# Release tracking for the down-projection weight and hidden rings in the FFN block pipeline

A Trainium2 kernel in raw Bass for eight cores, reviewed for correctness before it was run.

## The reference

~~~python
import numpy as np
import jax
import jax.numpy as jnp
def _softmax(x, axis=-1):
    return jax.nn.softmax(x, axis=axis)
def _gelu(x):
    return jax.nn.gelu(x, approximate=True)
def _silu(x):
    return jax.nn.silu(x)
def _sigmoid(x):
    return jax.nn.sigmoid(x)
def _layernorm(x, axis=-1, eps=1e-5):
    m = jnp.mean(x, axis=axis, keepdims=True)
    v = jnp.var(x, axis=axis, keepdims=True)
    return (x - m) / jnp.sqrt(v + eps)
def _scatter_add(tgt, idx, src, axis=0):
    return tgt.at[idx].add(src)
def _segment_sum(src, seg, n):
    return jax.ops.segment_sum(src, seg, n)
kernel_name = 'mk_sandwich_d1_jaxref_2048_5f0d7f'
def setup_inputs(seed: int = 0):
    np.random.seed(seed)
    _w = jnp.asarray
    def _L0_attn_setup():
        import jax, jax.numpy as jnp
        import numpy as np
        import math
        D = 256
        N = 2048
        B = 8
        N_PLUS_1 = 2048
        key = jax.random.key(seed)
        k1, k2, k3, k4, k5 = jax.random.split(key, 5)
        scale = 1.0 / math.sqrt(D)
        return {'Z_in': jax.random.normal(k1, (B, D + 1, N), dtype=jnp.float32), 'A_l': jax.random.normal(k2, (D, D), dtype=jnp.float32) * scale, 'r_l': jax.random.normal(k3, (1,), dtype=jnp.float32), 'B_l': jax.random.normal(k4, (D, D), dtype=jnp.float32) * scale, 'C_l': jax.random.normal(k5, (D, D), dtype=jnp.float32) * scale}
    _L0_attn_in = _L0_attn_setup()
    def _L0_ffn_setup():
        import jax, jax.numpy as jnp
        import numpy as np
        HIDDEN = 2048
        INTER = 5632
        B, S = (2, 2048)
        def _ternary(key, shape):
            return jax.random.randint(key, shape, -1, 2).astype(jnp.float32)
        key = jax.random.key(seed)
        ks = jax.random.split(key, 7)
        x = jax.random.normal(ks[0], (B, S, HIDDEN), dtype=jnp.float32)
        gate_w = _ternary(ks[1], (INTER, HIDDEN))
        up_w = _ternary(ks[2], (INTER, HIDDEN))
        down_w = _ternary(ks[3], (HIDDEN, INTER))
        gate_s = jax.random.uniform(ks[4], (INTER,), minval=0.01, maxval=0.1, dtype=jnp.float32)
        up_s = jax.random.uniform(ks[5], (INTER,), minval=0.01, maxval=0.1, dtype=jnp.float32)
        down_s = jax.random.uniform(ks[6], (HIDDEN,), minval=0.01, maxval=0.1, dtype=jnp.float32)
        return {'x': x, 'gate_w': gate_w, 'up_w': up_w, 'down_w': down_w, 'gate_s': gate_s, 'up_s': up_s, 'down_s': down_s}
    _L0_ffn_in = _L0_ffn_setup()
    _d = {
        "L0_attn_Z_in": _L0_attn_in["Z_in"],
        "L0_attn_A_l": _L0_attn_in["A_l"],
        "L0_attn_r_l": _L0_attn_in["r_l"],
        "L0_attn_B_l": _L0_attn_in["B_l"],
        "L0_attn_C_l": _L0_attn_in["C_l"],
        "L0_ffn_gate_w": _L0_ffn_in["gate_w"],
        "L0_ffn_up_w": _L0_ffn_in["up_w"],
        "L0_ffn_down_w": _L0_ffn_in["down_w"],
        "L0_ffn_gate_s": _L0_ffn_in["gate_s"],
        "L0_ffn_up_s": _L0_ffn_in["up_s"],
        "L0_ffn_down_s": _L0_ffn_in["down_s"],
    }
    _x0 = _d["L0_attn_Z_in"]
    _d["L0_attn_Z_in"] = jax.random.normal(jax.random.fold_in(jax.random.key(seed), 1), (4, 2048, 2048), dtype=_x0.dtype)
    del _x0
    return _d
def reference(L0_attn_Z_in, L0_attn_A_l, L0_attn_r_l, L0_attn_B_l, L0_attn_C_l, L0_ffn_gate_w, L0_ffn_up_w, L0_ffn_down_w, L0_ffn_gate_s, L0_ffn_up_s, L0_ffn_down_s):
    def _L0_attn_ref(Z_in, A_l, r_l, B_l, C_l):
        import jax, jax.numpy as jnp
        import numpy as np
        import math
        D = 256
        N = 2048
        B = 8
        N_PLUS_1 = 2048
        X = Z_in[:, :D, :]
        Y = Z_in[:, D:, :]
        U = jnp.einsum('ij,bjn->bin', B_l, X)
        W = jnp.einsum('ij,bjn->bin', C_l, X)
        scores = jnp.einsum('bdn,bdm->bnm', U, W)
        att = jax.nn.relu(scores)
        att = att.at[:, N_PLUS_1 - 1, N_PLUS_1 - 1].set(0.0)
        X_att = jnp.einsum('bdn,bnm->bdm', X, att)
        X_out = X + jnp.einsum('ij,bjm->bim', A_l, X_att)
        Y_out = Y + r_l * jnp.einsum('bdn,bnm->bdm', Y, att)
        return jnp.concatenate([X_out, Y_out], axis=1)
    def _L0_ffn_ref(x, gate_w, up_w, down_w, gate_s, up_s, down_s):
        import jax, jax.numpy as jnp
        import numpy as np
        HIDDEN = 2048
        INTER = 5632
        B, S = (2, 2048)
        def _ternary(key, shape):
            return jax.random.randint(key, shape, -1, 2).astype(jnp.float32)
        b, s, h = x.shape
        xf = x.reshape(b * s, h)
        g = jnp.einsum('th,ih->ti', xf, gate_w) * gate_s
        u = jnp.einsum('th,ih->ti', xf, up_w) * up_s
        hdn = jax.nn.silu(g) * u
        out = jnp.einsum('ti,hi->th', hdn, down_w) * down_s
        return out.reshape(b, s, -1)
    x = L0_attn_Z_in
    x = x + _layernorm(_L0_attn_ref(_layernorm(x, axis=-1), L0_attn_A_l, L0_attn_r_l, L0_attn_B_l, L0_attn_C_l), axis=-1)
    x = x + _layernorm(_L0_ffn_ref(_layernorm(x, axis=-1), L0_ffn_gate_w, L0_ffn_up_w, L0_ffn_down_w, L0_ffn_gate_s, L0_ffn_up_s, L0_ffn_down_s), axis=-1)
    return x
~~~

## The kernel before

This version failed with a data race:

~~~text
RaceCondition: Single-core race (core 0)
READ(dwb) without proper synchronization with prior op WRITE(dwb) that updates d0 to 32, but this READ only waited on d0 >= 16. The prior op is SDMA packets on SWDGE queue 0 (qPoolDynamic) engines 0,1,2,3,4,5,6,7,8,9,10,11,12,13,14,15 (#19 on engine 0).
Prior Instruction I-172 :  PL DMACopy out=[dt.bfloat16@dwb_set:[[16384, 128], [1, 2048]]] in=[dt.float32@dw_set+2097152:[[2048, 128], [1, 2048]]] queue=qPoolDynamic mode=Copy oob_is_err=True cce_op=AluOpType.bypass single_packet=False ant_dge_precooked=False  update:S[d0]+=16
Current Instruction I-3452 :  PE Matmult out=[dt.float32@ps_set:[[4096, 128], [1, 512]]] in=[dt.bfloat16@dwb_set:[[16384, 128], [1, 512]], dt.bfloat16@hdn_set+256:[[12288, 128], [1, 128]]] start_tensor_calc=True stop_tensor_calc=False tile_size=(128, 128) tile_position=(0, 0) 
~~~

~~~python
from contextlib import ExitStack
import numpy as np
import ml_dtypes
import concourse.bass as bass
import concourse.mybir as mybir
from concourse.bass_utils import run_bass_kernel_spmd
F32 = mybir.dt.float32
BF16 = mybir.dt.bfloat16
AF = mybir.ActivationFunctionType
ALU = mybir.AluOpType
AX = mybir.AxisListType
P = 128
D = 2048
R = 1024
DT = R // P
NT = D // P
MQ = 512
NQ = D // MQ
J = 256
II = 5632
IT = II // P
HT = D // P
EPS = 1e-5
ORD = [2, 3, 0, 1, 4, 5, 6, 7]
BLKS = [4] * 9 + [8]
BASE = [sum(BLKS[:b]) for b in range(len(BLKS))]
NB = len(BLKS)
WS = 6
HS = 12
DS = 8
C_RL, C_MK, C_OM, C_LM, C_GS, C_US = 0, 1, 9, 17, 18, 62
C_N = 106
ENGS = ("sync", "gpsimd", "scalar", "vector", "tensor")
OWN = {"scalar": "AC", "vector": "DV", "tensor": "PE"}
class Prog:
    def __init__(self, nc, es):
        self.nc, self.es = nc, es
        self.sems, self.count = {}, {}
        self.lists = {e: [] for e in ENGS}
    def bump(self, name, n):
        if name not in self.sems:
            self.sems[name] = self.es.enter_context(self.nc.semaphore(name))
            self.count[name] = 0
        self.count[name] += n
        return (name, self.count[name])
    def put(self, eng, fn, after=(), sem=None, n=1):
        tok = self.bump(sem, n) if sem else None
        self.lists[eng].append((tuple(after), fn, sem, n))
        return tok
    def pe(self, fn, after=(), sig=True):
        return self.put("tensor", fn, after, "PE" if sig else None)
    def dv(self, fn, after=()):
        return self.put("vector", fn, after, "DV")
    def ac(self, fn, after=()):
        return self.put("scalar", fn, after, "AC")
    def dma(self, eng, sem, out, in_, after=()):
        return self.put(eng, lambda e: e.dma_start(out, in_), after, sem, 16)
    def emit(self):
        with self.nc.Block() as blk:
            for ename in ENGS:
                def body(eng, ename=ename):
                    seen = {}
                    for after, fn, sem, n in self.lists[ename]:
                        for tok in after:
                            if tok is None:
                                continue
                            s, v = tok
                            if v > seen.get(s, 0):
                                eng.wait_ge(self.sems[s], v)
                                seen[s] = v
                        if fn is None:
                            continue
                        ins = fn(eng)
                        if sem is not None:
                            ins.then_inc(self.sems[sem], n)
                blk_fn = {"sync": blk.sync, "gpsimd": blk.gpsimd,
                          "scalar": blk.scalar, "vector": blk.vector,
                          "tensor": blk.tensor}[ename]
                blk_fn(body)
def build_nc():
    nc = bass.Bass("TRN2", target_bir_lowering=False)
    t_x = nc.dram_tensor("x", [R, D], F32, kind="ExternalInput")
    t_xtop = nc.dram_tensor("xtop", [J, D], F32, kind="ExternalInput")
    t_bc = nc.dram_tensor("bc", [P, 3, 2, J], F32, kind="ExternalInput")
    t_cpk = nc.dram_tensor("cpk", [P, C_N], F32, kind="ExternalInput")
    t_idm = nc.dram_tensor("idm", [P, 2, P], BF16, kind="ExternalInput")
    t_gu = nc.dram_tensor("gu", [IT, P, 2, D], F32, kind="ExternalInput")
    t_dw = nc.dram_tensor("dw", [II, D], F32, kind="ExternalInput")
    t_ds = nc.dram_tensor("dsr", [P, D], F32, kind="ExternalInput")
    t_y = nc.dram_tensor("y", [R, D], F32, kind="ExternalOutput")
    t_sp = nc.dram_tensor("x1sp", [R, D], F32, kind="Internal")
    es = ExitStack()
    pg = Prog(nc, es)
    glob = ExitStack()
    def sb(name, shape, dtype=F32, stack=glob):
        return stack.enter_context(nc.sbuf_tensor(name, shape, dtype))
    cpk = sb("cpks", [P, C_N])
    idm = sb("idms", [P, 2, P], BF16)
    eps_c = sb("eps_c", [P, 1])
    warm = sb("warm", [P, 1])
    bnx = sb("bnx", [P, 2, 4, 6])
    mvx = sb("mvx", [P, 2, 2])
    lnx = sb("lnx", [P, 2])
    rx = sb("rx", [P, 2])
    bn6 = sb("bn6", [P, 4, 6])
    mv1 = sb("mv1", [P, DT, 2])
    nmu1 = sb("nmu1", [P, DT])
    e1 = sb("e1", [P, DT])
    lnt1 = sb("lnt1", [P, DT])
    sd1 = sb("sd1", [P, DT])
    sS = sb("sS", [P, DT])
    nacc = sb("nacc", [P, DT, NQ])
    sq1 = sb("sq1", [P, DT, 2])
    m1s = sb("m1s", [P, DT])
    q1s = sb("q1s", [P, DT])
    va = sb("va", [P, DT])
    lnA = sb("lnA", [P, DT])
    rN = sb("rN", [P, DT])
    cN = sb("cN", [P, DT])
    s2a = sb("s2a", [P, DT])
    q2a = sb("q2a", [P, DT])
    vb = sb("vb", [P, DT])
    lnB = sb("lnB", [P, DT])
    r2 = sb("r2", [P, DT])
    ng2 = sb("ng2", [P, DT])
    wsum = sb("wsum", [P, DT])
    wsq = sb("wsq", [P, DT])
    vw = sb("vw", [P, DT])
    lnW = sb("lnW", [P, DT])
    rW = sb("rW", [P, DT])
    bW = sb("bW", [P, DT])
    def views(size, *groups):
        out = []
        for group in groups:
            with ExitStack() as s:
                out.append([sb(n, sh, dt, s) for n, sh, dt in group])
        sb(f"hold{nc.sbuf_base}", [P, size // 4])
        return out
    ((lnfT,), (bcb, amixb, gT, _, Xn, V)) = views(
        32768,
        [("lnfT", [P, 2, HT, MQ], BF16)],
        [("bcb", [P, 2, 2, J], BF16), ("amixb", [P, 2, J], BF16),
         ("gT", [P, 2, J], BF16), ("padA", [P, 12288 // 4], F32),
         ("Xn", [P, 2, D], BF16), ("V", [P, 2, D], BF16)])
    ((att,), (acc,)) = views(
        65536, [("att", [P, NT, D], BF16)], [("acc", [P, DT, D], F32)])
    ((xT,), (dwb,)) = views(
        32768, [("xT", [P, DT, NT, P], BF16)], [("dwb", [P, DS, D], BF16)])
    ((_, xr), (wr,), (x1r,)) = views(
        49152,
        [("padB", [P, 16384 // 4], F32), ("xr", [P, 4, D], F32)],
        [("wr", [P, WS, 2, D], BF16)],
        [("x1r", [P, WS, D], F32)])
    ((vp, lc, pc), (stg,), (hdn, sg)) = views(
        28672,
        [("vp", [P, 2, D], F32), ("lc", [P, 2, D], BF16),
         ("pc", [P, D], BF16)],
        [("stg", [P, 3, 2, J], F32)],
        [("hdn", [P, HS, R], BF16), ("sg", [P, 2, MQ], BF16)])
    dsB = x1r[:, 2, :]
    psum = ExitStack()
    ps = psum.enter_context(nc.psum_tensor("ps", [P, 8, MQ], F32))
    def bank16(b):
        return ps[:, b, :].bitcast(BF16)
    T0B, SB, TRB = (0, 1, 2, 3), (4, 5), (6, 7)
    tok_bank = {b: () for b in range(8)}
    xtop_ld = {}
    for half in range(2):
        hs = slice(half * R, (half + 1) * R)
        for jt in range(2):
            xtop_ld[(jt, half)] = pg.dma(
                "sync", f"xt{jt}{half}", xr[:, 2 + jt, hs],
                t_xtop.ap()[jt * P:(jt + 1) * P, hs])
    bc_ld = pg.dma("scalar", "bc", stg[:, :, :, :], t_bc.ap())
    idm_ld = pg.dma("scalar", "idm", idm[:, :, :], t_idm.ap())
    cpk_ld = pg.dma("scalar", "cpk", cpk[:, :], t_cpk.ap())
    x_ld, spill, lnf_done, x1_tok = {}, {}, {}, {}
    xslot = [i % 4 for i in range(DT)]
    def load_x(i, after=()):
        dt = ORD[i]
        x_ld[i] = pg.dma("sync", f"xl{xslot[i]}", xr[:, xslot[i], :],
                         t_x.ap()[dt * P:(dt + 1) * P, :], after)
    load_x(0)
    load_x(1)
    eps_t = pg.dv(lambda e: e.memset(eps_c[:, :], EPS))
    pg.ac(lambda e: e.activation(warm[:, :], eps_c[:, :], AF.Ln,
                                 bias=eps_c[:, :]), [eps_t])
    bc_t = pg.ac(lambda e: e.copy(bcb[:, :, :, :], stg[:, 0:2, :, :]), [bc_ld])
    amx_t = pg.ac(lambda e: e.copy(amixb[:, :, :], stg[:, 2, :, :]), [bc_ld])
    g_t = []
    for kt in range(2):
        for it in range(2):
            t = pg.pe(lambda e, kt=kt, it=it: e.matmul(
                ps[:, TRB[kt], 0:J], bcb[:, 1, it, kt * P:(kt + 1) * P],
                bcb[:, 0, it, :], start=(it == 0), stop=(it == 1)),
                [bc_t], sig=(it == 1))
        g_t.append(pg.ac(lambda e, kt=kt: e.copy(
            gT[:, kt, :], ps[:, TRB[kt], 0:J]), [t]))
        tok_bank[TRB[kt]] = (g_t[-1],)
    for half in range(2):
        for jt in range(2):
            for c in (2 * half, 2 * half + 1):
                t = pg.dv(lambda e, jt=jt, c=c: e.bn_stats(
                    bnx[:, jt, c, :], xr[:, 2 + jt, c * MQ:(c + 1) * MQ]),
                    [xtop_ld[(jt, half)]])
    for jt in range(2):
        t = pg.dv(lambda e, jt=jt: e.bn_aggr(
            mvx[:, jt, :], bnx[:, jt, :, :].rearrange("p a b -> p (a b)")),
            [t])
    t = pg.ac(lambda e: e.activation(lnx[:, :], mvx[:, :, 1], AF.Ln,
                                     bias=eps_c[:, :]), [t])
    t = pg.ac(lambda e: e.activation(rx[:, :], lnx[:, :], AF.Exp,
                                     scale=-0.5), [t])
    xn_t = {}
    for half in range(2):
        hs = slice(half * R, (half + 1) * R)
        for jt in range(2):
            xn_t[(jt, half)] = pg.dv(lambda e, jt=jt, hs=hs: e.tensor_scalar(
                Xn[:, jt, hs], xr[:, 2 + jt, hs], mvx[:, jt, 0:1],
                rx[:, jt:jt + 1], ALU.subtract, ALU.mult), [t])
    load_x(2, [xn_t[(1, 1)]])
    load_x(3, [xn_t[(1, 1)]])
    st_tok, cast_tok, s_tok, e1_tok = {}, {}, {}, {}
    xT_t, pc_free = {}, []
    def prep_stats(i):
        dt, sl = ORD[i], xslot[i]
        for c in range(4):
            t = pg.dv(lambda e, c=c: e.bn_stats(
                bn6[:, c, :], xr[:, sl, c * MQ:(c + 1) * MQ]),
                [x_ld[i], st_tok.get(i - 1)])
        t = pg.dv(lambda e: e.bn_aggr(
            mv1[:, dt, :], bn6[:, :, :].rearrange("p a b -> p (a b)")), [t])
        st_tok[i] = t
        nm = pg.dv(lambda e: e.tensor_scalar_mul(
            nmu1[:, dt:dt + 1], mv1[:, dt, 0:1], -1.0), [t])
        e1_tok[i] = pg.dv(lambda e: e.tensor_scalar(
            e1[:, dt:dt + 1], mv1[:, dt, 1:2], EPS, EPS, ALU.add, ALU.mult),
            [t])
        return nm
    def prep_scale(i):
        dt = ORD[i]
        rl = cpk[:, C_RL:C_RL + 1]
        if dt < 2:
            a = pg.ac(lambda e: e.activation(
                lnt1[:, dt:dt + 1], mv1[:, dt, 1:2], AF.Ln, bias=eps_c[:, :]),
                [st_tok[i]])
            a = pg.ac(lambda e: e.activation(
                sd1[:, dt:dt + 1], lnt1[:, dt:dt + 1], AF.Exp, scale=0.5), [a])
            d = pg.dv(lambda e: e.tensor_tensor(
                sS[:, dt:dt + 1], sd1[:, dt:dt + 1],
                cpk[:, C_OM + dt:C_OM + dt + 1], ALU.mult), [a, cpk_ld])
            s_tok[i] = pg.dv(lambda e: e.scalar_tensor_tensor(
                sS[:, dt:dt + 1], cpk[:, C_MK + dt:C_MK + dt + 1], rl,
                sS[:, dt:dt + 1], ALU.mult, ALU.add), [d])
        else:
            s_tok[i] = pg.dv(lambda e: e.tensor_tensor(
                sS[:, dt:dt + 1], cpk[:, C_MK + dt:C_MK + dt + 1], rl,
                ALU.mult), [cpk_ld])
    def prep_cast(i, nm):
        dt, sl = ORD[i], xslot[i]
        cast_tok[i] = pg.ac(lambda e: e.activation(
            pc[:, :], xr[:, sl, :], AF.Identity, bias=nmu1[:, dt:dt + 1]),
            [nm, *pc_free])
    def evict(eng, out, in_, after):
        if eng == "scalar":
            return pg.ac(lambda e: e.copy(out, in_), after)
        return pg.dv(lambda e: e.tensor_copy(out, in_), after)
    def prep_tr(i):
        dt = ORD[i]
        outs = []
        if dt >= 2:
            for g in range(2):
                bk = TRB[g]
                for k in range(8):
                    nt = g * 8 + k
                    t = pg.pe(lambda e, bk=bk, k=k, nt=nt: e.transpose(
                        bank16(bk)[:, k * P:(k + 1) * P],
                        pc[:, nt * P:(nt + 1) * P], idm[:, 0, :]),
                        [cast_tok[i], idm_ld, *tok_bank[bk]] if k == 0 else (),
                        sig=(k == 7))
                ev = evict(("scalar", "vector")[g],
                           xT[:, dt, g * 8:g * 8 + 8, :],
                           bank16(bk).rearrange("p (k c) -> p k c", c=P), [t])
                tok_bank[bk] = (ev,)
                outs.append(ev)
        else:
            for g in range(4):
                bk = TRB[g % 2]
                for k in range(4):
                    nt = g * 4 + k
                    o = ps[:, bk, k * P:(k + 1) * P]
                    pg.pe(lambda e, o=o, nt=nt: e.matmul(
                        o, pc[:, nt * P:(nt + 1) * P], idm[:, 1, :],
                        start=True, stop=False),
                        [cast_tok[i], idm_ld, amx_t, *tok_bank[bk]]
                        if k == 0 else (), sig=False)
                    for jt in range(2):
                        t = pg.pe(lambda e, o=o, nt=nt, jt=jt: e.matmul(
                            o, Xn[:, jt, nt * P:(nt + 1) * P],
                            amixb[:, jt, dt * P:(dt + 1) * P],
                            start=False, stop=(jt == 1)),
                            sig=(k == 3 and jt == 1))
                ev = evict(("scalar", "vector")[g % 2],
                           xT[:, dt, g * 4:g * 4 + 4, :],
                           ps[:, bk, :].rearrange("p (k c) -> p k c", c=P),
                           [t])
                tok_bank[bk] = (ev,)
                outs.append(ev)
        pc_free[:] = [t]
        xT_t[i] = outs[-2:]
    nm0 = prep_stats(0)
    prep_scale(0)
    v_t = {}
    for q in range(NQ):
        for jt in range(2):
            bk = T0B[(q * 2 + jt) % 4]
            for kt in range(2):
                t = pg.pe(lambda e, q=q, jt=jt, kt=kt, bk=bk: e.matmul(
                    ps[:, bk, :], gT[:, kt, jt * P:(jt + 1) * P],
                    Xn[:, kt, q * MQ:(q + 1) * MQ],
                    start=(kt == 0), stop=(kt == 1)),
                    [g_t[1], xn_t[(1, q // 2)], *tok_bank[bk]]
                    if kt == 0 else (), sig=(kt == 1))
            v_t[(q, jt)] = evict(("scalar", "vector")[jt],
                                 V[:, jt, q * MQ:(q + 1) * MQ], ps[:, bk, :],
                                 [t])
            tok_bank[bk] = (v_t[(q, jt)],)
    prep_cast(0, nm0)
    att_tok = {}
    def score_mm(q, nt):
        bk = SB[nt % 2]
        for jt in range(2):
            t = pg.pe(lambda e, jt=jt: e.matmul(
                ps[:, bk, :], Xn[:, jt, nt * P:(nt + 1) * P],
                V[:, jt, q * MQ:(q + 1) * MQ],
                start=(jt == 0), stop=(jt == 1)),
                [v_t[(q, 0)], v_t[(q, 1)], *tok_bank[bk]] if jt == 0 else (),
                sig=(jt == 1))
        out = att[:, nt, q * MQ:(q + 1) * MQ]
        if nt % 2 == 0:
            r = pg.ac(lambda e: e.activation(out, ps[:, bk, :], AF.Relu), [t])
        else:
            r = pg.dv(lambda e: e.tensor_scalar_max(out, ps[:, bk, :], 0.0),
                      [t])
        tok_bank[bk] = (r,)
        if q == NQ - 1 and nt == NT - 1:
            r = pg.dv(lambda e: e.tensor_scalar(
                att[:, nt, D - 1:D], att[:, nt, D - 1:D],
                cpk[:, C_LM:C_LM + 1], None, ALU.mult), [r, cpk_ld])
        att_tok.setdefault(q, {})[nt % 2] = r
    t0_ctr = [0]
    t0_bank, t0_tok, v_epi = {}, {}, {}
    def t0_mm(i, q, nt):
        dt = ORD[i]
        if nt == 0:
            t0_bank[(i, q)] = T0B[t0_ctr[0] % 4]
            t0_ctr[0] += 1
        bk = t0_bank[(i, q)]
        t = pg.pe(lambda e: e.matmul(
            ps[:, bk, :], xT[:, dt, nt, :], att[:, nt, q * MQ:(q + 1) * MQ],
            start=(nt == 0), stop=(nt == NT - 1)),
            [*xT_t[i], *att_tok[q].values(), *tok_bank[bk]] if nt == 0 else (),
            sig=(nt == NT - 1))
        if nt == NT - 1:
            t0_tok[(i, q)] = t
    def epi(i, q):
        dt, bk, sl = ORD[i], t0_bank[(i, q)], xslot[i]
        qs = slice(q * MQ, (q + 1) * MQ)
        v_epi[(i, q)] = pg.dv(lambda e: e.scalar_tensor_tensor(
            vp[:, i % 2, qs], ps[:, bk, :], sS[:, dt:dt + 1], xr[:, sl, qs],
            ALU.mult, ALU.add, accum_out=nacc[:, dt, q:q + 1]),
            [t0_tok[(i, q)], s_tok[i], x1_tok.get(i - 2)])
        tok_bank[bk] = (v_epi[(i, q)],)
    sq1_t, ra_t, sqb_t, ltr_t, lnfT_t = {}, {}, {}, {}, {}
    def square1(i, half):
        dt = ORD[i]
        hs = slice(half * R, (half + 1) * R)
        sq1_t[i] = pg.ac(lambda e: e.activation(
            lc[:, i % 2, hs], vp[:, i % 2, hs], AF.Square,
            accum_out=sq1[:, dt, half:half + 1]),
            [v_epi[(i, 2 * half + 1)], ltr_t.get(i - 2), sq1_t.get(i)])
    def norm_a_dv(i):
        dt = ORD[i]
        c = slice(dt, dt + 1)
        a = pg.dv(lambda e: e.reduce_sum(m1s[:, c], nacc[:, dt, :], AX.X),
                  [v_epi[(i, 3)]])
        a = pg.dv(lambda e: e.scalar_tensor_tensor(
            va[:, c], m1s[:, c], -1.0 / (D * D), m1s[:, c],
            ALU.mult, ALU.mult), [a])
        b = pg.dv(lambda e: e.reduce_sum(q1s[:, c], sq1[:, dt, :], AX.X),
                  [sq1_t[i]])
        ra_t[i] = pg.dv(lambda e: e.scalar_tensor_tensor(
            va[:, c], q1s[:, c], 1.0 / D, va[:, c], ALU.mult, ALU.add),
            [a, b])
    def norm_a_ac(i):
        dt = ORD[i]
        c = slice(dt, dt + 1)
        a = pg.ac(lambda e: e.activation(
            lnA[:, c], va[:, c], AF.Ln, bias=e1[:, c]), [ra_t[i], e1_tok[i]])
        ra_t[i] = pg.ac(lambda e: e.activation(
            rN[:, c], lnA[:, c], AF.Exp, scale=-0.5), [a])
    cn_t = {}
    def x1(i):
        dt, sl = ORD[i], xslot[i]
        c = slice(dt, dt + 1)
        x1_tok[i] = pg.dv(lambda e: e.scalar_tensor_tensor(
            xr[:, sl, :], vp[:, i % 2, :], rN[:, c], xr[:, sl, :],
            ALU.mult, ALU.add, accum_out=s2a[:, c]),
            [ra_t[i], sq1_t[i]])
        spill[i] = pg.dma("sync", f"sp{i}",
                          t_sp.ap()[dt * P:(dt + 1) * P, :], xr[:, sl, :],
                          [x1_tok[i]])
    def square2(i):
        dt, sl = ORD[i], xslot[i]
        sqb_t[i] = pg.ac(lambda e: e.activation(
            lc[:, i % 2, :], xr[:, sl, :], AF.Square,
            accum_out=q2a[:, dt:dt + 1]), [x1_tok[i], sq1_t[i]])
    def norm_b_dv(i):
        dt = ORD[i]
        c = slice(dt, dt + 1)
        a = pg.dv(lambda e: e.scalar_tensor_tensor(
            vb[:, c], s2a[:, c], -1.0 / (D * D), s2a[:, c],
            ALU.mult, ALU.mult), [x1_tok[i]])
        cn_t[i] = pg.dv(lambda e: e.scalar_tensor_tensor(
            cN[:, c], m1s[:, c], -1.0 / D, rN[:, c], ALU.mult, ALU.mult),
            [ra_t[i]])
        sqb_t[i] = pg.dv(lambda e: e.scalar_tensor_tensor(
            vb[:, c], q2a[:, c], 1.0 / D, vb[:, c], ALU.mult, ALU.add),
            [a, sqb_t[i]])
    def norm_b_ac(i):
        dt, sl = ORD[i], xslot[i]
        c = slice(dt, dt + 1)
        a = pg.ac(lambda e: e.activation(
            lnB[:, c], vb[:, c], AF.Ln, bias=eps_c[:, :]), [sqb_t[i]])
        a = pg.ac(lambda e: e.activation(
            r2[:, c], lnB[:, c], AF.Exp, scale=-0.5), [a])
        b = pg.dv(lambda e: e.scalar_tensor_tensor(
            ng2[:, c], s2a[:, c], -1.0 / D, r2[:, c], ALU.mult, ALU.mult),
            [a])
        lnf_done[i] = pg.ac(lambda e: e.activation(
            lc[:, i % 2, :], xr[:, sl, :], AF.Identity, scale=r2[:, c],
            bias=ng2[:, c]), [b])
    def ltr(i):
        dt = ORD[i]
        for g in range(2):
            bk = TRB[g]
            for k in range(8):
                ht = g * 8 + k
                t = pg.pe(lambda e, bk=bk, k=k, ht=ht: e.transpose(
                    bank16(bk)[:, k * P:(k + 1) * P],
                    lc[:, i % 2, ht * P:(ht + 1) * P], idm[:, 0, :]),
                    [lnf_done[i], *tok_bank[bk]] if k == 0 else (),
                    sig=(k == 7))
            o = (dt % 4) * P
            ev = evict(("scalar", "vector")[g],
                       lnfT[:, dt // 4, g * 8:g * 8 + 8, o:o + P],
                       bank16(bk).rearrange("p (k c) -> p k c", c=P), [t])
            tok_bank[bk] = (ev,)
            lnfT_t.setdefault(dt // 4, {})[g] = ev
        ltr_t[i] = t
    w_ld, dw_ld, w_free, d_done = {}, {}, {}, {}
    def load_w(gi, after=()):
        s = gi % WS
        w_ld[gi] = pg.dma("gpsimd", f"w{s}", wr[:, s, :, :],
                          t_gu.ap()[gi], after)
    def load_dw(gi, after=()):
        s = gi % DS
        dw_ld[gi] = pg.dma("gpsimd", f"d{s}", dwb[:, s, :],
                           t_dw.ap()[gi * P:(gi + 1) * P, :], after)
    for nt in range(NT):
        score_mm(0, nt)
    prep_tr(0)
    nm = prep_stats(1)
    prep_scale(1)
    prep_cast(1, nm)
    for nt in range(NT):
        score_mm(1, nt)
        t0_mm(0, 0, nt)
    epi(0, 0)
    prep_tr(1)
    nm = prep_stats(2)
    prep_cast(2, nm)
    prep_scale(2)
    for nt in range(NT):
        score_mm(2, nt)
        t0_mm(0, 1, nt)
        t0_mm(1, 0, nt)
    epi(0, 1)
    epi(1, 0)
    square1(0, 0)
    prep_tr(2)
    load_w(0, [x_ld[3]])
    load_w(1, [x_ld[3]])
    for nt in range(NT):
        score_mm(3, nt)
        t0_mm(0, 2, nt)
        t0_mm(1, 1, nt)
    epi(0, 2)
    epi(1, 1)
    square1(1, 0)
    nm = prep_stats(3)
    prep_cast(3, nm)
    prep_scale(3)
    def t0(i, q):
        for nt in range(NT):
            t0_mm(i, q, nt)
        epi(i, q)
    t0(0, 3)
    square1(0, 1)
    norm_a_dv(0)
    norm_a_ac(0)
    x1(0)
    square2(0)
    t0(1, 2)
    prep_tr(3)
    norm_b_dv(0)
    norm_b_ac(0)
    t0(1, 3)
    square1(1, 1)
    load_x(4, [spill[0], lnf_done[0]])
    for i in range(2, DT):
        p = i - 1
        norm_a_dv(p)
        norm_a_ac(p)
        x1(p)
        square2(p)
        t0(i, 0)
        if i + 2 < DT:
            nm = prep_stats(i + 2)
            prep_scale(i + 2)
        t0(i, 1)
        ltr(i - 2)
        norm_b_dv(p)
        if i + 2 < DT:
            prep_cast(i + 2, nm)
        norm_b_ac(p)
        if i + 3 < DT:
            load_x(i + 3, [spill[p], lnf_done[p]])
        square1(i, 0)
        t0(i, 2)
        if i + 2 < DT:
            prep_tr(i + 2)
        t0(i, 3)
        square1(i, 1)
        if i == 5:
            for gi in range(4):
                load_dw(gi, [t0_tok[(3, 3)]])
    units = [[] for _ in range(NB)]
    units[0] = [(li, h) for h in range(2) for li in range(4)]
    for b in range(1, NB):
        units[b] = [(li, h) for li in range(BLKS[b]) for h in range(2)]
    units[-1][-4:] = [(6, 0), (7, 0), (6, 1), (7, 1)]
    UB0 = ((4, 5), (0, 1))
    UB = ((4, 5), (6, 7))
    sl_t, hd_t, hd_last, gu_last = {}, {}, {}, {}
    acc_t, un = {}, [0]
    def gu(b, u, li, h):
        gi = BASE[b] + li
        s, n = gi % WS, un[0]
        un[0] += 1
        gb, ub = (UB0 if b == 0 else UB)[u % 2]
        for ht in range(HT):
            t = pg.pe(lambda e, ht=ht: e.matmul(
                ps[:, gb, :], wr[:, s, 0, ht * P:(ht + 1) * P],
                lnfT[:, h, ht, :], start=(ht == 0), stop=(ht == HT - 1)),
                [w_ld[gi], *lnfT_t[h].values(), *tok_bank[gb]]
                if ht == 0 else (), sig=(ht == HT - 1))
        sl_t[n] = pg.ac(lambda e: e.activation(
            sg[:, n % 2, :], ps[:, gb, :], AF.Silu,
            scale=cpk[:, C_GS + gi:C_GS + gi + 1]),
            [t, hd_t.get(n - 2), *(pc_free if n < 2 else ())])
        tok_bank[gb] = (sl_t[n],)
        for ht in range(HT):
            t = pg.pe(lambda e, ht=ht: e.matmul(
                ps[:, ub, :], wr[:, s, 1, ht * P:(ht + 1) * P],
                lnfT[:, h, ht, :], start=(ht == 0), stop=(ht == HT - 1)),
                [*tok_bank[ub]] if ht == 0 else (), sig=(ht == HT - 1))
        w_free[gi] = t
        hs = gi % HS
        if gi < 4:
            free = [x1_tok[6]]
        elif gi < 8:
            free = [x1_tok[7]]
        elif gi < 12:
            free = [ltr_t[6], ltr_t[7]]
        else:
            free = [hd_last[gi - HS]]
        hd_t[n] = pg.dv(lambda e: e.scalar_tensor_tensor(
            hdn[:, hs, h * MQ:(h + 1) * MQ], ps[:, ub, :],
            cpk[:, C_US + gi:C_US + gi + 1], sg[:, n % 2, :],
            ALU.mult, ALU.mult), [t, sl_t[n], *free])
        tok_bank[ub] = (hd_t[n],)
        gu_last[(b, h)] = hd_t[n]
    def down(b, tt, banks, hc_outer=False):
        nb = BLKS[b]
        order = ([(li, hc) for hc in range(4) for li in range(nb)] if hc_outer
                 else [(li, hc) for li in range(nb) for hc in range(4)])
        for k, (li, hc) in enumerate(order):
            gi = BASE[b] + li
            first, last = k == 0, k == len(order) - 1
            w = []
            if first:
                w = [gu_last[(b, tt // 4)],
                     *(t for bk in banks for t in tok_bank[bk])]
            if tt == 0:
                w.append(dw_ld[gi])
            t = pg.pe(lambda e, gi=gi, li=li, hc=hc: e.matmul(
                ps[:, banks[hc], :],
                hdn[:, gi % HS, tt * P:(tt + 1) * P],
                dwb[:, gi % DS, hc * MQ:(hc + 1) * MQ],
                start=(li == 0), stop=(li == nb - 1)), w, sig=last)
        d_done[b] = t
        for li in range(nb):
            hd_last[BASE[b] + li] = t
        src = ps[:, banks[0]:banks[0] + 4, :]
        dst = acc[:, tt, :].rearrange("p (a b) -> p a b", b=MQ)
        if b == 0:
            acc_t[tt] = pg.dv(lambda e: e.tensor_copy(dst, src), [t])
        else:
            acc_t[tt] = pg.dv(lambda e: e.tensor_tensor(
                dst, dst, src, ALU.add), [t, acc_t[tt]])
        for bk in banks:
            tok_bank[bk] = (acc_t[tt],)
    last = DT - 1
    gu(0, 0, *units[0][0])
    norm_a_dv(last)
    norm_a_ac(last)
    x1(last)
    square2(last)
    ltr(last - 1)
    gu(0, 1, *units[0][1])
    norm_b_dv(last)
    norm_b_ac(last)
    for gi, i in ((2, 4), (3, 5), (4, 6), (5, 7)):
        load_w(gi, [spill[i], lnf_done[i]])
    gu(0, 2, *units[0][2])
    ltr(last)
    gu(0, 3, *units[0][3])
    for u in range(4, 8):
        gu(0, u, *units[0][u])
    next_w, next_dw = [WS], [4]
    def more_w():
        gi = next_w[0]
        if gi < IT and gi - WS in w_free:
            load_w(gi, [w_free[gi - WS]])
            next_w[0] += 1
    def more_dw():
        gi = next_dw[0]
        if gi < IT and (gi < DS or gi - DS in hd_last):
            load_dw(gi, [t0_tok[(7, 3)]] if gi < DS else [hd_last[gi - DS]])
            next_dw[0] += 1
    for _ in range(4):
        more_w()
        more_dw()
    fin = {}
    for b in range(1, NB):
        for u, (li, h) in enumerate(units[b]):
            gu(b, u, li, h)
            if u < 8:
                down(b - 1, u, (0, 1, 2, 3))
            if u == 7:
                more_dw()
            if h == 1:
                more_w()
                if u != 7:
                    more_dw()
        for _ in range(4):
            more_dw()
    x1_ld = {}
    x1_at = [3, 4, 5, 0, 1, 3, 4, 5]
    inv = {dt: i for i, dt in enumerate(ORD)}
    ds_ld = pg.dma("sync", "dsb", dsB, t_ds.ap(), [w_free[38]])
    def load_x1(tt, after):
        x1_ld[tt] = pg.dma("sync", f"xo{x1_at[tt]}", x1r[:, x1_at[tt], :],
                           t_sp.ap()[tt * P:(tt + 1) * P, :],
                           [spill[inv[tt]], after])
    for tt, gi in enumerate((39, 40, 41, 42, 43)):
        load_x1(tt, w_free[gi])
    b = NB - 1
    fin_t, w_t, rw_t, nrm_t, sqw_t, out_t = {}, {}, {}, {}, {}, {}
    junk = lnfT[:, 0, 0:4, :].rearrange("p a b -> p (a b)")
    def tail_a(tt):
        w_t[tt] = pg.dv(lambda e: e.scalar_tensor_tensor(
            acc[:, tt, :], acc[:, tt, :], 1.0, dsB, ALU.mult, ALU.mult,
            accum_out=wsum[:, tt:tt + 1]), [acc_t[tt], ds_ld])
        sqw_t[tt] = pg.ac(lambda e: e.activation(
            junk, acc[:, tt, :], AF.Square, accum_out=wsq[:, tt:tt + 1]),
            [w_t[tt], sqw_t.get(tt - 1), w_free[IT - 1]])
    def tail_b(tt):
        c = slice(tt, tt + 1)
        a = pg.dv(lambda e: e.scalar_tensor_tensor(
            vw[:, c], wsum[:, c], -1.0 / (D * D), wsum[:, c],
            ALU.mult, ALU.mult), [w_t[tt]])
        a = pg.dv(lambda e: e.scalar_tensor_tensor(
            vw[:, c], wsq[:, c], 1.0 / D, vw[:, c], ALU.mult, ALU.add),
            [a, sqw_t[tt]])
        a = pg.ac(lambda e: e.activation(
            lnW[:, c], vw[:, c], AF.Ln, bias=eps_c[:, :]), [a])
        a = pg.ac(lambda e: e.activation(
            rW[:, c], lnW[:, c], AF.Exp, scale=-0.5), [a])
        d = pg.dv(lambda e: e.scalar_tensor_tensor(
            bW[:, c], wsum[:, c], -1.0 / D, rW[:, c], ALU.mult, ALU.mult),
            [a])
        d = pg.dv(lambda e: e.tensor_tensor(
            bW[:, c], bW[:, c], cN[:, c], ALU.add), [d, cn_t[inv[tt]]])
        nrm_t[tt] = d
    def tail_c(tt, parts):
        c = slice(tt, tt + 1)
        n = D // parts
        for k in range(parts):
            ks = slice(k * n, (k + 1) * n)
            a = pg.ac(lambda e, ks=ks: e.activation(
                acc[:, tt, ks], acc[:, tt, ks], AF.Identity,
                scale=rW[:, c], bias=bW[:, c]), [nrm_t[tt]])
            d = pg.dv(lambda e, ks=ks: e.tensor_tensor(
                acc[:, tt, ks], acc[:, tt, ks], x1r[:, x1_at[tt], ks],
                ALU.add), [a, x1_ld[tt]])
            out_t[(tt, k)] = pg.dma(
                "sync", f"y{k}", t_y.ap()[tt * P:(tt + 1) * P, ks],
                acc[:, tt, ks], [d])
        fin[tt] = d
        if tt < 3:
            load_x1(tt + 5, d)
    for tt in range(DT):
        down(b, tt, (0, 1, 2, 3) if tt % 2 == 0 else (4, 5, 6, 7), True)
        tail_a(tt)
        if tt >= 1:
            tail_c(tt - 1, 1)
        tail_b(tt)
    tail_c(DT - 1, 4)
    pg.put("sync", None, list(out_t.values()))
    pg.emit()
    psum.close()
    glob.close()
    es.close()
    return nc
def kernel(L0_attn_Z_in, L0_attn_A_l, L0_attn_r_l, L0_attn_B_l, L0_attn_C_l,
           L0_ffn_gate_w, L0_ffn_up_w, L0_ffn_down_w, L0_ffn_gate_s,
           L0_ffn_up_s, L0_ffn_down_s):
    f32 = np.float32
    Z = np.asarray(L0_attn_Z_in, dtype=f32)
    A_l = np.asarray(L0_attn_A_l, dtype=f32)
    r_l = np.asarray(L0_attn_r_l, dtype=f32)
    B_l = np.asarray(L0_attn_B_l, dtype=f32)
    C_l = np.asarray(L0_attn_C_l, dtype=f32)
    gate_w = np.asarray(L0_ffn_gate_w, dtype=f32)
    up_w = np.asarray(L0_ffn_up_w, dtype=f32)
    down_w = np.asarray(L0_ffn_down_w, dtype=f32)
    gate_s = np.asarray(L0_ffn_gate_s, dtype=f32)
    up_s = np.asarray(L0_ffn_up_s, dtype=f32)
    down_s = np.asarray(L0_ffn_down_s, dtype=f32)
    def pack_w(w):
        return w.T.reshape(HT, P, IT, P).transpose(2, 1, 0, 3).reshape(
            IT, P, D)
    def two(m):
        return m.reshape(2, P, J).transpose(1, 0, 2)
    gu = np.ascontiguousarray(
        np.stack([pack_w(gate_w), pack_w(up_w)], axis=2))
    dw = np.ascontiguousarray(down_w.T)
    ds = np.ascontiguousarray(np.broadcast_to(down_s.reshape(1, D), (P, D)))
    eye = np.eye(P, dtype=f32)
    nc = build_nc()
    in_maps = []
    for c in range(8):
        b, h = c // 2, c % 2
        xr = np.ascontiguousarray(Z[b, h * R:(h + 1) * R, :])
        xtop = np.ascontiguousarray(Z[b, :J, :])
        amix = A_l.T if h == 0 else np.zeros((J, J), f32)
        bc = np.ascontiguousarray(
            np.stack([two(B_l), two(C_l), two(amix)], axis=1))
        cpk = np.zeros((P, C_N), f32)
        cpk[:, C_RL] = r_l[0]
        cpk[:, C_MK:C_MK + DT] = 1.0
        if h == 0:
            cpk[:, C_MK:C_MK + 2] = 0.0
            cpk[:, C_OM:C_OM + 2] = 1.0
        cpk[:, C_LM] = 1.0
        cpk[P - 1, C_LM] = 0.0
        cpk[:, C_GS:C_GS + IT] = gate_s.reshape(IT, P).T
        cpk[:, C_US:C_US + IT] = up_s.reshape(IT, P).T
        idm = np.stack([eye, eye * (0.0 if h == 0 else 1.0)], axis=1)
        in_maps.append({
            "x": xr, "xtop": xtop, "bc": bc, "cpk": cpk,
            "idm": np.ascontiguousarray(idm).astype(ml_dtypes.bfloat16),
            "gu": gu, "dw": dw, "dsr": ds,
        })
    res = run_bass_kernel_spmd(nc, in_maps, core_ids=list(range(8)))
    out = np.empty((4, D, D), f32)
    for c in range(8):
        b, h = c // 2, c % 2
        out[b, h * R:(h + 1) * R, :] = res.results[c]["y"]
    return out
~~~

## The change

The FFN streams down-projection weights through an eight-slot ring `dwb` and keeps gated activations in a twelve-slot ring `hdn`, while the down projection of one block runs between the gate/up units of the next. The change publishes a block's release token `hd_last` only after its last token tile (`tt == DT - 1`), so that a slot is reloaded once every tile has read it. The unused `d_done` bookkeeping is removed.

~~~diff
--- before.py
+++ after.py
@@ -457,9 +457,9 @@
                        bank16(bk).rearrange("p (k c) -> p k c", c=P), [t])
             tok_bank[bk] = (ev,)
             lnfT_t.setdefault(dt // 4, {})[g] = ev
         ltr_t[i] = t
-    w_ld, dw_ld, w_free, d_done = {}, {}, {}, {}
+    w_ld, dw_ld, w_free = {}, {}, {}
     def load_w(gi, after=()):
         s = gi % WS
         w_ld[gi] = pg.dma("gpsimd", f"w{s}", wr[:, s, :, :],
                           t_gu.ap()[gi], after)
@@ -608,11 +608,11 @@
                 ps[:, banks[hc], :],
                 hdn[:, gi % HS, tt * P:(tt + 1) * P],
                 dwb[:, gi % DS, hc * MQ:(hc + 1) * MQ],
                 start=(li == 0), stop=(li == nb - 1)), w, sig=last)
-        d_done[b] = t
-        for li in range(nb):
-            hd_last[BASE[b] + li] = t
+        if tt == DT - 1:
+            for li in range(nb):
+                hd_last[BASE[b] + li] = t
         src = ps[:, banks[0]:banks[0] + 4, :]
         dst = acc[:, tt, :].rearrange("p (a b) -> p a b", b=MQ)
         if b == 0:
             acc_t[tt] = pg.dv(lambda e: e.tensor_copy(dst, src), [t])
~~~

## The check

The check is the build for the chip, then a run in the instruction-level simulator with its race detector on. The run must end, and the outputs must be finite and agree with the reference within bounds. The ways it can end:

A. it passes
B. a data race: two accesses to the same memory (SBUF, PSUM or DRAM) that nothing orders, a PSUM bank conflict among them
C. a semaphore race: a wait that different increments can meet, or an increment or clear that is not ordered with a wait and can change what the wait sees
D. deadlock or hang: instructions wait on each other for ever, whether the build finds the cycle, the simulator stops, or the run times out
E. NaN or inf turns up in an output or on the way
F. wrong values: finite, but they differ from the reference by more than the check allows
G. a read of memory that was never written or still holds another tile's data, or an access out of bounds
H. the build refuses the kernel: no space, an operand or instruction that the hardware rules do not allow, or a check of the builder such as low-precision accumulation
I. the chip stops the program with an error

## The review, before the run

**`dwb` ring (riskiest, the reported race).** The gpsimd DMA in `load_dw` writes it, and PE reads it in `down` for eight values of `tt`.
- Before, `hd_last` was set at every `tt`. `more_dw` at b=1, u=1 could therefore load gi=8 into slot 0 behind the token of tile 1, while tiles 2..7 still had to read gi=0.
- Now `gi - DS in hd_last` is false until `down(b-1, 7)` has been emitted, and the token is that tile's last matmul. PE finishes matmuls in order, so all eight tiles are covered.
- The write-after-write order is transitive: PE waited on `dw_ld[gi-8]` at `tt == 0`.

**Are all loads still issued before use?**
- `next_dw` is 8 entering b=1. At u=7, gi=8 is loaded, and the trailing four calls load 9, 10 and 11; gi=12 stops because 4 is not yet in `hd_last`.
- Each later block adds four, so `next_dw` is 40 entering b=9.
- There, u=7 loads 40, u=9 loads 41, u=11 loads 42 and u=14 loads 43.
- `down(b, 0)` always finds its `dw_ld` keys, the final block's 36..43 included. There is no KeyError.

**`hdn` ring.** `free = [hd_last[gi - HS]]` needs keys that are now set later.
- gi=12 (b=3) needs 0, set at b=1. gi=43 (b=9) needs 31, set at b=8.
- Blocks 8 and 9 fill slots 8..11 and 0..7, which are disjoint.

**Deadlock.** The gpsimd queue at b=1 is w10, w11, w12, dw8 (waits for `down(0,7)`), w13, dw9..11. PE reaches `down(0,7)` using w4..w7 and dw0..3, all queued earlier. Block 2 needs w8..w11, also earlier. At b=9, w42 and w43 precede dw40. There is no cycle.

**`wr` slots.** In the block loop `more_w` runs only at h=1. At b=1, u=1 it loads gi=10 behind `w_free[4]`, which is final by then. In block 9 the reordered last four units come after all w loads have been issued.

**Tail aliases.**
- `dsB` is slot 2, released by `w_free[38]` (38 % 6 = 2).
- `x1_at` 3, 4, 5, 0, 1 matches gi 39..43 modulo 6. Tiles 5, 6 and 7 reuse slots 3, 4 and 5 behind the DVE add that read them.
- Reads of `t_sp` wait on `spill[inv[tt]]`.
- `junk` over `lnfT` waits on `w_free[IT - 1]`, the last gate/up matmul.

**PSUM.** Gate/up uses banks 4..7 from b=1, and `down` uses 0..3. The final block alternates 0..3 and 4..7. The first matmul of each `down` waits on `tok_bank` of all four banks, and each bank holds one open group started at `li == 0`.

**Same-engine order.** `acc_t`, `w_t`, `sqw_t` and `nrm_t` are chained by explicit waits, including DVE on DVE.

**Numerics.** Dropping the mean shift is consistent: `cN` is restored through `bW`. `e1` is (var+eps)·eps, as the scaled layernorm needs. The masked corner, `amix`, `sS` and the weight packing agree with the reference. Operands are bf16 and accumulation is fp32, with layernorm between stages. Errors should stay near a percent or below.

**Coverage by the earlier run.** It reached the `down(0, 2)` matmul, so the attention stage, block 0 and most aliasing had already executed without a report. The later blocks and the tail are new ground, and final values were never compared in the evidence shown.

**Least trusted place.** `out_t` uses `f"y{k}"`, so eight output DMAs share `y0` with no waits between them. The closing `pg.put("sync", None, list(out_t.values()))` emits waits for 16, 32, ..., 128. The Trainium skill's DMA page warns that two DMAs in flight on one semaphore can fill each other's count, so the intermediate waits prove nothing about one transfer. Only 128 matters, though: it needs all eight, nothing is reused on the smaller values, and all eight go out on one queue. A strict semaphore check could still object.

A 77%, B 5%, C 8%, D 1%, E 1%, F 5%, G 1%, H 1%, I 1%.

Forecast: A

## The result

The version failed with a semaphore race.

~~~text
SemaphoreRace: SP (I-127) waits for semaphore $142 y0 >= 64, which can be met by SP (I-109) (incremented it to 64) and also by SP (I-117) (incremented it to 128): on hardware the wait may pass after either.
~~~

## The repair

A later version passed the same check. Against the failing version:

~~~diff
--- before.py
+++ after.py
@@ -728,7 +728,7 @@
             tail_c(tt - 1, 1)
         tail_b(tt)
     tail_c(DT - 1, 4)
-    pg.put("sync", None, list(out_t.values()))
+    pg.put("sync", None, [(f"y{k}", pg.count[f"y{k}"]) for k in range(4)])
     pg.emit()
     psum.close()
     glob.close()
~~~

## Why

The fault lies in lines that the change did not touch. `tail_c` sends each output tile with `pg.dma("sync", f"y{k}", ...)`, and the program closes with `pg.put("sync", None, list(out_t.values()))`.

**The increments.** `tail_c(tt - 1, 1)` is called for tiles 0 to 6, each with a single part, so `k` is 0 and the semaphore is `y0`. `tail_c(DT - 1, 4)` then sends tile 7 in four parts, on `y0`, `y1`, `y2` and `y3`. Each DMA adds 16. `y0` therefore receives eight increments, with tokens 16, 32, 48, 64, 80, 96, 112 and 128. `y1`, `y2` and `y3` receive one each.

**The waits.** `out_t` holds a token for every one of those eleven DMAs. `emit` issues a wait whenever `v > seen.get(s, 0)`. The tokens of `y0` rise, so all eight become separate waits on the sync engine, after all the DMAs have been issued.

**What is missing.** Each output DMA waits only on `[d]`, the DVE add that produced its data. No instruction waits on `y0` between two of these DMAs, so several may be in flight together. The order of issue does not fix which of them have supplied the increments behind a count such as 64. The Trainium skill's DMA page says that completion is not FIFO per issuing engine, and that two transfers in flight on one semaphore can fill each other's count.

**The message.** The wait in the report is `y0 >= 64`. Counted in program order, 64 is the fourth increment (tile 3) and 128 is the eighth (the first part of tile 7). The tool names `I-109`, "incremented it to 64", and `I-117`, "incremented it to 128". The wait cannot tell which of the two transfers it has seen. That ambiguity is what the checker refuses.

**The repair.** Its only changed line replaces the token list by `[(f"y{k}", pg.count[f"y{k}"]) for k in range(4)]`. That gives one wait per semaphore, at its final count: 128 for `y0` and 16 for each of the others. The seven intermediate waits disappear. A wait for 128 can be met only when all eight DMAs have added their full 16, so no subset of them meets it.

The failing list also held a wait for 128 on `y0` and one for 16 on each of the others. The guarantee at the end of the kernel is therefore the same before and after. The repair removes intermediate waits, of which the one for 64 identified no particular transfer, and it adds no protection for data.

**The change under review.** The `tt == DT - 1` gate and the removal of `d_done` have nothing to do with this message. The closing wait was the same in the version before, whose report was the race on `dwb`. The later version keeps the gate and passes, so that race is gone there.

**Not settled.** The report does not show why the wait for 64 was named and not the one for 16, 32 or 48. It does not say whether the failing version had any other fault, but a version differing in this one line passed.

## On a chip

Probably no harm on a chip: by the Trainium skill's DMA page an intermediate wait could pass early, but by the code the next instructions are further waits up to 128, which needs all eight transfers, and nothing is reused on the smaller counts. This rests on the code and that page; no run on a chip is shown.

## The review in hindsight

The review named the exact place and chose another letter. It quoted the closing `pg.put`, listed the waits for 16 to 128, recalled the rule on shared semaphores, and still gave C only 8%.

The step that went wrong is "Only 128 matters, though: it needs all eight, nothing is reused on the smaller values, and all eight go out on one queue." The first two clauses are right about the data. They do not close the suspicion, because a semaphore race here means a wait that different increments can meet, whether or not data depends on it. The third clause gives no comfort, since one queue does not fix which transfers' increments fill a count below the total.

The code showed it before any run. Eight `y0` DMAs with only `[d]` as their condition, followed by a wait for 64, below the total, meet that definition as it stands.

The review's account of `hd_last` and the rings is consistent with the later pass.

## What to carry to other kernels

For each DMA semaphore, count the increments that can be in flight together and list every value waited for. A wait below the total, on a semaphore whose transfers nothing orders, can be reported as a semaphore race even when a later wait makes the data safe. A final drain should wait once per semaphore, at its full count. After a race has been repaired, read the code behind the old stopping point as new, because the earlier run could end before its faults were reported.
